# A change to a kernel

A Trainium2 kernel in Tile. Each change is traced through the code before it is run; then its result is given, and at the end why.

## The kernel

This version passes the check below. Parts that the changes do not touch are left out, as marked.

~~~python
from contextlib import ExitStack
import numpy as np
import concourse.bass as bass
import concourse.tile as tile
from concourse import mybir
from concourse.masks import make_identity
from concourse._compat import with_exitstack
F32 = mybir.dt.float32
FR = mybir.dt.float32r
BF = mybir.dt.bfloat16
AF = mybir.ActivationFunctionType
ALU = mybir.AluOpType
AX = mybir.AxisListType
# ... lines 14 to 19 stand in the diff
    x_in = a["x"]
    B, S, D = x_in.shape
    NT = S // P
    H, DH = 16, 64
    depth = a["L0_ffn_Wqkv"].shape[0]
# ... lines 25 to 32 stand in the diff
        return pst.tile([P, 512], F32, tag="tr", name=name)
    def so_bank(name):
        return pso.tile([P, 512], F32, tag="so", name=name)
    ident = cp.tile([P, P], F32, tag="ident", name="ident")
    make_identity(nc, ident)
    def split(hi, lo, src, hi_eng=None):
        if hi_eng is nc.vector:
            nc.vector.tensor_copy(hi, src)
        else:
            nc.scalar.copy(hi, src)
        nc.vector.tensor_tensor(out=lo, in0=src, in1=hi, op=ALU.subtract)
    def mm3(out, lh, ll, rh, rl, start=True, stop=True):
        nc.tensor.matmul(out, lhsT=lh, rhs=rh, start=start, stop=False)
        nc.tensor.matmul(out, lhsT=lh, rhs=rl, start=False, stop=False)
        nc.tensor.matmul(out, lhsT=ll, rhs=rh, start=False, stop=stop)
    wp = ctx.enter_context(tc.tile_pool(name="wp", bufs=2))
    stg = ctx.enter_context(tc.tile_pool(name="stg", bufs=2))
    wk = ctx.enter_context(tc.tile_pool(name="wk", bufs=2))
    pools = {}
    def load_split(pool, shape, srcs, tag, name, bufs):
        hi = pool.tile(shape, FR, tag=tag + "h", name=name + "h", bufs=bufs)
        lo = pool.tile(shape, FR, tag=tag + "l", name=name + "l", bufs=bufs)
        n = int(np.prod(shape[1:]))
        raw = stg.tile([P, 768], F32, tag="raw", name=name + "r")
        rv = raw[: shape[0], :n]
# ... lines 58 to 65 stand in the diff
            for sl, src in srcs:
                nc.gpsimd.tensor_tensor(out=lo[sl], in0=rv[sl], in1=hi[sl], op=ALU.subtract)
        return hi, lo
    mhalf = cp.tile([P, 1], F32, tag="mhalf", name="mhalf")
    nc.gpsimd.memset(mhalf, -0.5)
    def rsqrt(dst, src):
        sh = list(src.shape)
        e = mhalf
# ... lines 74 to 81 stand in the diff
        mv = wk.tile([P, NT, 2], F32, tag="lnmv", name=name + "mv")
        for t in range(NT):
            nc.vector.bn_stats(out=st[:, t, :], in_=pt[:, t * P : (t + 1) * P])
        for t in range(NT):
            nc.vector.bn_aggr(out=mv[:, t, :], in_=st[:, t, :])
        rs = wk.tile([P, NT, 1], F32, tag="lnrs", name=name + "rs")
        nc.vector.tensor_scalar(out=rs, in0=mv[:, :, 1:2], scalar1=EPS, scalar2=None, op0=ALU.add)
        rsqrt(rs, rs)
        tn = wk.tile([P, NT, P], F32, tag="xn", name=name + "tn")
        for t in range(NT):
            nc.vector.tensor_scalar(
                out=tn[:, t, :],
                in0=pt[:, t * P : (t + 1) * P],
                scalar1=mv[:, t, 0:1],
                scalar2=rs[:, t, :],
                op0=ALU.subtract,
# ... lines 98 to 105 stand in the diff
    X = cp.tile([P, B, S + 1], F32, tag="X", name="X")
    nc.gpsimd.memset(X[64:P, :, 0:1], 0.0)
    def put_x(b, src0, src1):
        nc.vector.tensor_copy(X[0:64, b, 0:S], src0)
        nc.vector.tensor_copy(X[64:P, b, 1 : S + 1], src1)
    def add_x(b, src):
        nc.vector.tensor_tensor(out=X[0:64, b, 0:S], in0=X[0:64, b, 0:S], in1=src[0:64], op=ALU.add)
# ... lines 113 to 120 stand in the diff
        hf = DH // 2
        for j, nm in ((0, "L0_ffn_q_scale"), (2, "L0_ffn_k_scale")):
            src = a[nm][l : l + 1, :]
            nc.sync.dma_start(out=sc[:, j, :], in_=src.broadcast_to([P, DH]))
            nc.sync.dma_start(out=sc[:, j + 1, 0:hf], in_=src[:, hf:DH].broadcast_to([P, hf]))
            nc.sync.dma_start(out=sc[:, j + 1, hf:DH], in_=src[:, 0:hf].broadcast_to([P, hf]))
        tl = wp.tile([P, 4, NT, DH], F32, tag="tl", name=f"tl{l}")
        for j in range(4):
            nc.gpsimd.tensor_tensor(
# ... lines 130 to 328 stand in the diff
        )
        xh = wk.tile([P, S], FR, tag="yh", name="xh" + n0)
# ... lines 331 to 357 stand in the diff
            )
    xT = cp.tile([P, B, S], F32, tag="xT", name="xT")
    def load_xT():
        for b in range(B):
            xt = wk.tile([P, NT, P], F32, tag="ge", name=f"xt{b}")
            nc.sync.dma_start(out=xt, in_=x_in[b].rearrange("(t p) d -> p t d", p=P))
            pt = tr_bank(f"ptx{b}")
            for t in range(NT):
                nc.tensor.transpose(pt[:, t * P : (t + 1) * P], xt[:, t, :], ident)
            nc.scalar.copy(xT[:, b, :], pt)
    def new_x(b, acc, nm):
        z = wk.tile([P, S], F32, tag="ge", name="z" + nm)
        nc.vector.tensor_tensor(out=z, in0=xT[:, b, :], in1=acc, op=ALU.add)
        pc = to_chan(layer_norm_tok(z, nm), nm)
        nc.scalar.copy(xT[:, b, :], pc)
    def stage_a(ap):
        Wh = {}
        for n in "qkvg":
            for h2 in range(2):
                src = a["L0_attn_W" + n][:, h2 * 512 : h2 * 512 + 512]
                Wh[n, h2] = load_split(ap, [P, 512], [(slice(None), src)], f"A{n}{h2}", f"A{n}{h2}", 1)
        wo = ap.tile([P, 8, P], F32, tag="Awo", name="Awo")
        nc.sync.dma_start(out=wo, in_=a["L0_attn_Wo"].rearrange("(c p) m -> p c m", p=P))
# ... lines 381 to 383 left out
        nc.sync.dma_start(out=ba, in_=a["L0_attn_ba"].unsqueeze(0).broadcast_to([P, H]))
# ... lines 385 to 388 left out
        nc.vector.tensor_scalar(out=gn, in0=gn, scalar1=0.5, scalar2=None, op0=ALU.mult)
# ... lines 390 to 392 left out
        cb = ap.tile([P, 2, P], BF, tag="Acb", name="Acb")
        nc.vector.tensor_copy(cb[:, 0, :], ident)
# ... lines 395 to 398 left out
        nselb = ap.tile([48, H], BF, tag="Anselb", name="Anselb")
        nc.vector.tensor_copy(nselb, nsel)
        nselp = ap.tile([48, H, 64], BF, tag="Anselp", name="Anselp")
        nc.vector.tensor_copy(nselp, nsel.unsqueeze(2).to_broadcast([48, H, 64]))
        for b in range(B):
            nb = f"A{b}"
            xh = wk.tile([P, S], FR, tag="yh", name="xh" + nb)
            xl = wk.tile([P, S], FR, tag="yl", name="xl" + nb)
            split(xh, xl, xT[:, b, :])
            pz = tr_bank("pz" + nb)[:, 0 : NT * H]
# ... lines 409 to 412 left out
            z = ap.tile([P, NT, H], F32, tag="Az", name="z" + nb, bufs=2)
            nc.vector.tensor_tensor(
                out=z,
                in0=pz.rearrange("p (t h) -> p t h", t=NT),
                in1=ba.unsqueeze(1).to_broadcast([P, NT, H]),
                op=ALU.add,
            )
            e = ap.tile([P, NT, H], F32, tag="Ae", name="e" + nb, bufs=2)
            nc.scalar.activation(e, z, AF.Abs)
            nc.scalar.activation(e, e, AF.Exp, scale=-1.0)
            nc.scalar.activation(e, e, AF.Ln, bias=1.0)
            sp = ap.tile([P, NT * H], F32, tag="Asp", name="sp" + nb, bufs=2)
            nc.vector.scalar_tensor_tensor(
                out=sp.rearrange("p (t h) -> p t h", t=NT), in0=z, scalar=0.0, in1=e, op0=ALU.max, op1=ALU.add
            )
            pc = tr_bank("pc" + nb)
            nc.tensor.matmul(pc[:, 0:64], lhsT=tri, rhs=sp, start=True, stop=True)
            nc.tensor.matmul(pc[:, 64:128], lhsT=ones, rhs=sp, start=True, stop=True)
            c = ap.tile([P, NT, H], F32, tag="Ac", name="c" + nb, bufs=2)
            nc.vector.tensor_copy(c, pc[:, 0:64].rearrange("p (t h) -> p t h", t=NT))
            kd = ap.tile([P, NT, H], F32, tag="Akd", name="kd" + nb, bufs=2)
            nc.vector.tensor_tensor(out=kd, in0=c, in1=pc[:, 64:128].rearrange("p (t h) -> p t h", t=NT), op=ALU.subtract)
            nc.scalar.activation(kd, kd, AF.Exp)
            cs = ap.tile([P, NT, 3, H], BF, tag="Acs", name="cs" + nb, bufs=2)
            rr = ap.tile([P, NT, H], F32, tag="Ae", name="rr" + nb, bufs=2)
            nc.vector.tensor_copy(cs[:, :, 0, :], c)
            nc.vector.tensor_tensor(out=rr, in0=c, in1=cs[:, :, 0, :], op=ALU.subtract)
            nc.vector.tensor_copy(cs[:, :, 1, :], rr)
            nc.vector.tensor_tensor(out=rr, in0=rr, in1=cs[:, :, 1, :], op=ALU.subtract)
            nc.vector.tensor_copy(cs[:, :, 2, :], rr)
            pct = pst.tile([P, 1024], BF, tag="tr", name="pct" + nb)[0:48, 0:S]
            for t in range(NT):
                nc.tensor.transpose(pct[:, t * P : (t + 1) * P], cs[:, t].rearrange("p s h -> p (s h)"), idb)
            cT = ap.tile([48, S], BF, tag="AcT", name="cT" + nb, bufs=2)
            nc.vector.tensor_copy(cT, pct)
            acc = so_bank("acc" + nb)
            for h2 in range(2):
                v = ap.tile([P, NT, 512], F32, tag="Av", name=f"v{nb}{h2}", bufs=2)
                for t in range(NT):
                    pv = mm_bank(f"pv{nb}{h2}{t}")
                    ts = slice(t * P, (t + 1) * P)
                    mm3(pv, xh[:, ts], xl[:, ts], *Wh["v", h2])
                    nc.scalar.copy(v[:, t, :], pv)
                oS = ap.tile([P, 4, S], F32, tag="AoS", name=f"oS{nb}{h2}", bufs=2)
                mv = ap.tile([P, 4, 2], F32, tag="Amv", name=f"mv{nb}{h2}", bufs=2)
                for p in range(4):
                    pr = h2 * 4 + p
                    nm = f"{nb}{pr}"
                    qk = []
                    for n in "qk":
                        wh, wl = Wh[n, h2]
                        pq = mm_bank(f"p{n}{nm}")
                        mm3(pq, wh[:, p * P : (p + 1) * P], wl[:, p * P : (p + 1) * P], xh, xl)
                        th = ap.tile([P, S], F32, tag="Ath", name=f"th{n}{nm}", bufs=2)
                        nc.scalar.activation(th, pq, AF.Tanh, scale=0.5)
                        q = ap.tile([P, S], F32, tag="A" + n, name=f"{n}{nm}", bufs=2)
                        nc.vector.scalar_tensor_tensor(out=q, in0=th, scalar=1.0, in1=pq, op0=ALU.add, op1=ALU.mult)
                        qk.append(q)
                    q, k = qk
                    pe = mm_bank(f"pe{nm}")
                    nc.tensor.matmul(
                        pe, lhsT=nselp[:, 2 * pr : 2 * pr + 2, :].rearrange("k e d -> k (e d)"), rhs=cT, start=True, stop=True
                    )
                    eb = ap.tile([P, S], F32, tag="Aeb", name=f"eb{nm}", bufs=2)
                    nc.scalar.activation(eb, pe, AF.Exp)
                    qd = ap.tile([P, S], F32, tag="Aqd", name=f"qd{nm}", bufs=2)
                    nc.gpsimd.tensor_tensor(out=qd, in0=q, in1=eb, op=ALU.mult)
                    pk = tr_bank(f"pk{nm}")
                    for t in range(NT - 1):
                        nc.tensor.transpose(pk[:, t * P : (t + 1) * P], k[:, t * P : (t + 1) * P], ident)
                    kt = ap.tile([P, NT - 1, 2, 64], F32, tag="Akt", name=f"kt{nm}", bufs=1)
                    nc.vector.tensor_tensor(
                        out=kt,
                        in0=pk[:, 0 : 3 * P].rearrange("p (t e d) -> p t e d", t=3, e=2),
                        in1=kd[:, 0:3, 2 * pr : 2 * pr + 2].unsqueeze(3).to_broadcast([P, 3, 2, 64]),
                        op=ALU.mult,
                    )
                    pu = tr_bank(f"pu{nm}")
# ... lines 491 to 499 left out
                    st = ap.tile([P, NT - 1, 64], F32, tag="Ast", name=f"st{nm}", bufs=1)
                    nc.vector.tensor_copy(st[:, 0, :], pu[:, 0:64])
# ... lines 502 to 510 left out
                    po = so_bank(f"po{nm}")
                    for e2 in range(2):
                        h = 2 * pr + e2
                        rows = slice(e2 * 64, e2 * 64 + 64)
# ... lines 515 to 525 left out
                        dk = ap.tile([P, NT, P], F32, tag="Adk", name=f"dk{nm}{e2}", bufs=2)
                        for t in range(NT):
                            nc.scalar.activation(dk[:, t, :], pd[:, t * P : (t + 1) * P], AF.Exp, bias=c[:, t, h : h + 1])
                        ps = so_bank(f"ps{nm}{e2}")
                        for t in range(NT):
                            ts = slice(t * P, (t + 1) * P)
                            nc.tensor.matmul(ps[:, ts], lhsT=k[rows, ts], rhs=q[rows, ts], start=True, stop=True)
                        nc.vector.tensor_tensor(out=dk, in0=ps.rearrange("p (t i) -> p t i", t=NT), in1=dk, op=ALU.mult)
                        for t in range(NT):
                            ts = slice(t * P, (t + 1) * P)
# ... lines 536 to 549 left out
                pg = tr_bank("pgn" + nm)
                nc.tensor.matmul(pg[:, 0:4], lhsT=blk, rhs=mv[:, :, 0], start=True, stop=True)
                gs = ap.tile([P, 4, 4], F32, tag="Ags", name="gs" + nm, bufs=2)
                mh, t0, t1, sc = (gs[:, j, :] for j in range(4))
# ... lines 554 to 563 left out
                for p in range(4):
                    pr = h2 * 4 + p
                    nm = f"{nb}{pr}"
                    wh, wl = Wh["g", h2]
# ... lines 568 to 579 left out
    def stage_b(ap):
        SK = a["ctx_1024"].shape[1]
        BK = B * SK
        raw = ap.tile([P, 4, P], F32, tag="Braw", name="Braw")
# ... lines 584 to 591 left out
        pt = tr_bank("Bpt")
        nc.tensor.transpose(pt[:, 0:BK], raw[0:BK, 0, :], ident[0:BK, 0:BK])
        nc.tensor.transpose(pt[:, P : 2 * P], raw[:, 2, :], ident)
        nc.tensor.transpose(pt[:, 2 * P : 3 * P], raw[:, 3, :], ident)
        T = ap.tile([P, 3, P], F32, tag="BT", name="BT")
        nc.scalar.copy(T[:, 0, 0:BK], pt[:, 0:BK])
        nc.scalar.copy(T[:, 1:3, :], pt[:, P : 3 * P].rearrange("p (c n) -> p c n", c=2))
        ctxT, W2T, W3T = T[:, 0, 0:BK], T[:, 1, :], T[:, 2, :]
        pk = tr_bank("Bpk")
        nc.tensor.matmul(pk[:, 0:BK], lhsT=W2T, rhs=ctxT, start=True, stop=True)
        kT = ap.tile([P, BK], F32, tag="BkT", name="BkT")
        nc.vector.tensor_scalar(out=kT, in0=pk[:, 0:BK], scalar1=bb[:, 1:2], scalar2=None, op0=ALU.add)
        pm = tr_bank("Bpm")
        nc.tensor.matmul(pm[:, 0:BK], lhsT=raw[:, 1, :], rhs=kT, start=True, stop=True)
        nc.tensor.matmul(pm[0:1, P : P + BK], lhsT=bb[:, 0:1], rhs=kT, start=True, stop=True)
# ... lines 607 to 610 left out
        pw = tr_bank("Bpw")
        cw = ap.tile([SK, B, P], F32, tag="Bcw", name="Bcw")
        for b in range(B):
            nc.tensor.matmul(pw[0:SK, b * P : (b + 1) * P], lhsT=ctxT[:, b * SK : (b + 1) * SK], rhs=W3T, start=True, stop=True)
        nc.vector.tensor_copy(cw, pw[0:SK, 0 : B * P].rearrange("p (b n) -> p b n", b=B))
        for b in range(B):
            nm = f"B{b}"
            pq = tr_bank("pq" + nm)[:, 0 : NT * SK].rearrange("p (t k) -> p t k", t=NT)
# ... lines 619 to 623 left out
            mx = ap.tile([P, NT], F32, tag="Bmx", name="mx" + nm, bufs=2)
            nc.vector.tensor_reduce(out=mx, in_=pq, op=ALU.max, axis=AX.X)
            e = ap.tile([P, NT, SK], F32, tag="Be", name="e" + nm, bufs=2)
            nc.vector.tensor_tensor(out=e, in0=pq, in1=mx.unsqueeze(2).to_broadcast([P, NT, SK]), op=ALU.subtract)
            nc.scalar.activation(e, e, AF.Exp, scale=1.0 / 32.0)
            su = ap.tile([P, NT], F32, tag="Bsu", name="su" + nm, bufs=2)
            nc.vector.tensor_reduce(out=su, in_=e, op=ALU.add, axis=AX.X)
            nc.vector.reciprocal(su, su)
            nc.vector.tensor_tensor(out=e, in0=e, in1=su.unsqueeze(2).to_broadcast([P, NT, SK]), op=ALU.mult)
            pp = tr_bank("pp" + nm)
            for t in range(NT):
                nc.tensor.transpose(pp[0:SK, t * P : (t + 1) * P], e[:, t, :], ident)
            pT = ap.tile([SK, S], F32, tag="BpT", name="pT" + nm, bufs=2)
            nc.scalar.copy(pT, pp[0:SK, :])
            py = mm_bank("py" + nm)
            nc.tensor.matmul(py, lhsT=cw[:, b, :], rhs=pT, start=True, stop=True)
            new_x(b, py, nm)
    load_xT()
    if "A" in stages:
        with tc.tile_pool(name="apool", bufs=1) as ap:
            stage_a(ap)
    if "B" in stages:
        with tc.tile_pool(name="bpool", bufs=1) as ap:
# ... lines 647 to 659 stand in the diff
            nc.vector.tensor_tensor(out=z[0:64], in0=X[0:64, b, 0:S], in1=xT[0:64, b, :], op=ALU.add)
            nc.vector.tensor_tensor(out=z[64:P], in0=X[64:P, b, 1 : S + 1], in1=xT[64:P, b, :], op=ALU.add)
        else:
            z = xT[:, b, :]
        tn = layer_norm_tok(z, f"z{b}")
        nc.sync.dma_start(out=a["out"][b].rearrange("(t p) d -> p t d", p=P), in_=tn)
def constants():
    f = np.float32
    half = np.arange(0, 64, 2, dtype=f)
    inv_freq = (f(1.0) / np.power(f(10000.0), half / f(64), dtype=f)).astype(f)
    t = np.arange(512, dtype=f)
    fr = (t[:, None] * inv_freq[None, :]).astype(f)
    base = ((half + f(0.4 * 64)) / f(1.4 * 64)).astype(f)
    power = ((t - f(256)) / f(16)).astype(f)
    sc = np.power(base[None, :], power[:, None], dtype=f)
    inv = (f(1.0) / sc).astype(f)
    cos, sin = np.cos(fr), np.sin(fr)
    cat = lambda u, v: np.concatenate([u, v], -1)
    tabs = np.stack(
        [
            cat(cos * sc, cos * sc) * f(8.0),
            cat(-sin * sc, sin * sc) * f(8.0),
            cat(cos * inv, cos * inv),
            cat(-sin * inv, sin * inv),
# ... lines 684 to 701 stand in the diff
            (k[:, None] <= k[None, :]).astype(f),
            np.ones((128, 128), f),
            (k[:, None] // 64 == k[None, :] // 64).astype(f) / f(64),
            np.where(k[:, None] <= k[None, :], f(0), f(NEG)).astype(f),
        ],
        axis=1,
    )
    nsel = -(np.arange(48)[:, None] % 16 == np.arange(16)[None, :]).astype(f)
    return {"c_tabs": tabs, "c_mask": mask, "c_att": np.ascontiguousarray(att), "c_nsel": nsel}
_INS = [
    "x",
    "ctx_1024",
    "L0_attn_Wq",
    "L0_attn_Wk",
    "L0_attn_Wv",
    "L0_attn_Wg",
    "L0_attn_Wa",
    "L0_attn_ba",
    "L0_attn_Wo",
    "L0_attn_gn_w",
    "L0_attn_gn_b",
# ... lines 723 to 727 left out
    "L0_ffn_Wqkv",
    "L0_ffn_q_scale",
    "L0_ffn_k_scale",
    "L0_ffn_Wo",
# ... lines 732 to 738 left out
def kernel(**inputs):
# ... lines 740 to 742 left out
    data = {n: np.ascontiguousarray(inputs[n]) for n in _INS}
# ... lines 744 to 753 left out
~~~

## The check

Each version is built for the chip and then run in the instruction-level simulator with its race detector on. The run must end, and the outputs must be finite and agree with the reference within bounds. A version can fail by a data race, a semaphore race, a deadlock, NaN or inf, wrong values, a read of memory that it has not written, or a refusal by the build. The simulator fills memory that was never written with NaN and refuses most reads of bytes that still belong to an earlier tile. Tile gives a tile its slot at its first write; tiles of one tag take their slots in the order in which the code first writes them, while other ready work may be reordered; a deadlock over slots is found when the kernel is built.

## Change 1, to the kernel above

~~~diff
--- before.py
+++ after.py
@@ -14,6 +14,7 @@
 PSUM = bass.MemoryType.PSUM
 P = 128
 NEG = -1e30
+FC = (0, 114, 227)
 @with_exitstack
 def kernel_body(ctx, tc, a, stages="ABC"):
     nc = tc.nc
@@ -25,8 +26,11 @@
     EPS = 1e-5
     cp = ctx.enter_context(tc.tile_pool(name="cp", bufs=1))
     psm = ctx.enter_context(tc.tile_pool(name="psm", bufs=3, space=PSUM))
+    psf = ctx.enter_context(tc.tile_pool(name="psf", bufs=1, space=PSUM))
     pst = ctx.enter_context(tc.tile_pool(name="pst", bufs=2, space=PSUM))
-    pso = ctx.enter_context(tc.tile_pool(name="pso", bufs=3, space=PSUM))
+    pso = ctx.enter_context(tc.tile_pool(name="pso", bufs=2, space=PSUM))
+    def f_bank(name):
+        return psf.tile([P, 512], F32, tag="f", name=name)
     def mm_bank(name):
         return psm.tile([P, 512], F32, tag="mm", name=name)
     def tr_bank(name):
@@ -58,8 +62,8 @@
         if len(shape) == 3:
             rv = rv.rearrange("p (c n) -> p c n", c=shape[1])
         for sl, src in srcs:
-            nc.gpsimd.dma_start(out=hi[sl], in_=src)
             nc.sync.dma_start(out=rv[sl], in_=src)
+        nc.scalar.copy(hi, rv)
         if len(shape) == 2:
             nc.gpsimd.tensor_tensor(out=lo, in0=rv, in1=hi, op=ALU.subtract)
         else:
@@ -74,8 +78,8 @@
         while len(e.shape) < len(sh):
             e = e.unsqueeze(2)
         nc.gpsimd.tensor_tensor(out=dst, in0=src, in1=e.to_broadcast(sh), op=ALU.pow)
-    def layer_norm_tok(src, name):
-        pt = tr_bank(name + "pt")
+    def layer_norm_tok(src, name, bank=None):
+        pt = (bank or tr_bank)(name + "pt")
         for t in range(NT):
             nc.tensor.transpose(pt[:, t * P : (t + 1) * P], src[:, t * P : (t + 1) * P], ident)
         st = wk.tile([P, NT, 6], F32, tag="lnst", name=name + "st")
@@ -98,8 +102,8 @@
                 op1=ALU.mult,
             )
         return tn
-    def to_chan(tn, name):
-        pt = tr_bank(name + "pc")
+    def to_chan(tn, name, bank=None):
+        pt = (bank or tr_bank)(name + "pc")
         for t in range(NT):
             nc.tensor.transpose(pt[:, t * P : (t + 1) * P], tn[:, t, :], ident)
         return pt
@@ -113,8 +117,24 @@
         nc.vector.tensor_tensor(out=X[64:P, b, 1 : S + 1], in0=X[64:P, b, 1 : S + 1], in1=src[64:P], op=ALU.add)
     tabs = cp.tile([P, 4, NT, DH], F32, tag="tabs", name="tabs")
     nc.sync.dma_start(out=tabs, in_=a["c_tabs"])
-    msk = cp.tile([P, 2, P], F32, tag="msk", name="msk")
+    msk = cp.tile([P, 2, 64], F32, tag="msk", name="msk")
     nc.sync.dma_start(out=msk, in_=a["c_mask"])
+    mskb = cp.tile([P, 2, 64], BF, tag="mskb", name="mskb")
+    nc.vector.tensor_copy(mskb, msk)
+    identb = cp.tile([P, P], BF, tag="identb", name="identb")
+    nc.vector.tensor_copy(identb, ident)
+    vdp = ctx.enter_context(tc.tile_pool(name="vdp", bufs=2, space=bass.MemoryType.DRAM))
+    def load_half(W, l, h2):
+        wqkv = a["L0_ffn_Wqkv"][l]
+        for j, n in enumerate("qkv"):
+            c0 = j * 1024 + h2 * 512
+            W[n, h2] = load_split(wp, [P, 512], [(slice(None), wqkv[:, c0 : c0 + 512])], "w" + n, f"w{n}{l}{h2}", 2)
+    def load_wo(W, l, h2):
+        wo = wp.tile([P, 4, P], F32, tag="wo", name=f"wo{l}{h2}")
+        nc.sync.dma_start(
+            out=wo, in_=a["L0_ffn_Wo"][l, h2 * 512 : h2 * 512 + 512].rearrange("(c p) m -> p c m", p=P)
+        )
+        W["o", h2] = wo
     def load_layer(l):
         W = {}
         sc = wp.tile([P, 4, DH], F32, tag="sc", name=f"sc{l}")
@@ -130,199 +150,206 @@
                 out=tl[:, j], in0=tabs[:, j], in1=sc[:, j : j + 1, :].to_broadcast([P, NT, DH]), op=ALU.mult
             )
         W["tl"] = tl
-        wqkv = a["L0_ffn_Wqkv"][l]
-        for h2 in range(2):
-            for j, n in enumerate("qkv"):
-                c0 = j * 1024 + h2 * 512
-                W[n, h2] = load_split(wp, [P, 512], [(slice(None), wqkv[:, c0 : c0 + 512])], "w" + n, f"w{n}{l}{h2}", 2)
-            wo = a["L0_ffn_Wo"][l].rearrange("(f u x e d) m -> f x d u e m", f=2, u=2, x=2, e=2)
-            hi = wp.tile([P, 4, P], FR, tag="woh", name=f"woh{l}{h2}", bufs=2)
-            lo = wp.tile([P, 4, P], FR, tag="wol", name=f"wol{l}{h2}", bufs=2)
-            raw = stg.tile([P, 768], F32, tag="raw", name=f"wor{l}{h2}")
-            rv = raw[:, :512].rearrange("p (c n) -> p c n", c=4)
-            for x in range(2):
-                for u in range(2):
-                    sl = slice(x * 64, x * 64 + 64)
-                    nc.gpsimd.dma_start(out=hi[sl, 2 * u : 2 * u + 2], in_=wo[h2, x, :, u])
-                    nc.sync.dma_start(out=rv[sl, 2 * u : 2 * u + 2], in_=wo[h2, x, :, u])
-            nc.gpsimd.tensor_tensor(out=lo, in0=rv, in1=hi, op=ALU.subtract)
-            W["o", h2] = (hi, lo)
         bi = wp.tile([P, 16], F32, tag="bi", name=f"bi{l}")
         nc.gpsimd.memset(bi, 0.0)
         b1 = a["L0_ffn_b1"][l]
         for c in range(6):
-            n0 = (c // 3) * 341 + (c % 3) * 114
-            w = 114 if c % 3 < 2 else 113
-            nc.sync.dma_start(out=bi[:w, c : c + 1], in_=b1[n0 : n0 + w].unsqueeze(1))
+            n0 = (c // 3) * 341 + FC[c % 3]
+            nc.sync.dma_start(out=bi[:114, c : c + 1], in_=b1[n0 : n0 + 114].unsqueeze(1))
         for j, nm in ((6, "L0_ffn_b2"), (7, "L0_ffn_ln_g"), (8, "L0_ffn_ln_b")):
             nc.sync.dma_start(out=bi[:, j : j + 1], in_=a[nm][l].unsqueeze(1))
         W["bi"] = bi
         W["1"] = load_split(wp, [P, 682], [(slice(None), a["L0_ffn_W1"][l])], "w1", f"w1{l}", 2)
         w2 = a["L0_ffn_W2"][l]
-        W["2"] = load_split(
-            wp,
-            [114, 3, P],
-            [
-                ((slice(0, 114), slice(0, 2)), w2[0:228].rearrange("(c p) m -> p c m", p=114)),
-                ((slice(0, 113), 2), w2[228:341]),
-            ],
-            "w2",
-            f"w2{l}",
-            2,
-        )
+        w2t = wp.tile([114, 3, P], F32, tag="w2", name=f"w2{l}")
+        nc.sync.dma_start(out=w2t[:, 0:2], in_=w2[0:228].rearrange("(c p) m -> p c m", p=114))
+        nc.gpsimd.memset(w2t[0:1, 2], 0.0)
+        nc.sync.dma_start(out=w2t[1:114, 2], in_=w2[228:341])
+        W["2"] = w2t
         return W
-    def sum64(dst, src, name):
-        hs = pools["c"].tile([P, 8, 32], F32, tag="hs", name=name)
-        nc.gpsimd.tensor_tensor(out=hs, in0=src[:, :, 0:32], in1=src[:, :, 32:64], op=ALU.add)
-        nc.vector.tensor_reduce(out=dst, in_=hs, op=ALU.add, axis=AX.X)
-    def attn(l, b, W):
+    NKB, NVB = 3, 3
+    ring = {}
+    def setup_attn():
+        ck = pools["c"]
+        ring["kb"] = [ck.tile([P, 4, 2, P], F32, tag=f"kb{i}", name=f"kb{i}", bufs=1) for i in range(NKB)]
+        ring["vb"] = [ck.tile([P, 4, 2, 256], F32, tag=f"vb{i}", name=f"vb{i}", bufs=1) for i in range(NVB)]
+        for z in ring["kb"] + ring["vb"]:
+            nc.gpsimd.memset(z, 0.0)
+        ring["i"] = 0
+        nc.scalar.preload_act_table_set("natural_log_exp_and_others")
+    def prep(l, b, bst):
         n0 = f"{l}{b}"
         yh = wk.tile([P, S], FR, tag="yh", name="yh" + n0)
         yl = wk.tile([P, S], FR, tag="yl", name="yl" + n0)
         split(yh, yl, X[:, b, 0:S])
+        bst["y"] = (yh, yl)
+    def unit(l, b, h2, t, W, bst):
+        ck = pools["c"]
+        n0 = f"{l}{b}"
+        nm = f"{n0}{h2}{t}"
+        ts = slice(t * P, (t + 1) * P)
+        yh, yl = bst["y"]
         tl = W["tl"]
-        for h2 in range(2):
-            kT = pools["c"].tile([P, 4, 32 + S], F32, tag="kT", name=f"kT{n0}{h2}")
-            nc.gpsimd.memset(kT[:, :, 0:32], 0.0)
-            oTh = pools["c"].tile([P, 4, S], FR, tag="oTh", name=f"oTh{n0}{h2}")
-            oTl = pools["c"].tile([P, 4, S], FR, tag="oTl", name=f"oTl{n0}{h2}", bufs=1)
-            vprev = None
-            for t in range(NT):
-                nm = f"{n0}{h2}{t}"
-                ts = slice(t * P, (t + 1) * P)
-                rots = []
-                for j, n in enumerate("qk"):
-                    ps = mm_bank(f"p{n}{nm}")
-                    wh, wl = W[n, h2]
-                    mm3(ps, yh[:, ts], yl[:, ts], wh, wl)
-                    sq = pools["c"].tile([P, 512], F32, tag="sq", name=f"sq{n}{nm}")
-                    nc.scalar.activation(sq, ps, AF.Square)
-                    n2 = pools["c"].tile([P, 8], F32, tag="n2", name=f"n2{n}{nm}", bufs=4)
-                    sum64(n2, sq.rearrange("p (h d) -> p h d", d=DH), f"q2{n}{nm}")
-                    r = pools["c"].tile([P, 8], F32, tag="r", name=f"r{n}{nm}", bufs=4)
-                    nc.vector.tensor_scalar(out=n2, in0=n2, scalar1=1e-24, scalar2=None, op0=ALU.max)
-                    rsqrt(r, n2)
-                    qn = pools["c"].tile([P, 8, DH], F32, tag="qn", name=f"qn{n}{nm}")
-                    nc.vector.tensor_tensor(
-                        out=qn,
-                        in0=ps.rearrange("p (h d) -> p h d", d=DH),
-                        in1=r.unsqueeze(2).to_broadcast([P, 8, DH]),
-                        op=ALU.mult,
-                    )
-                    t1 = pools["c"].tile([P, 8, DH], F32, tag="t1", name=f"t1{n}{nm}")
-                    nc.vector.tensor_tensor(
-                        out=t1, in0=qn, in1=tl[:, 2 * j, t : t + 1, :].to_broadcast([P, 8, DH]), op=ALU.mult
-                    )
-                    t2 = pools["c"].tile([P, 8, DH], F32, tag="t2", name=f"t2{n}{nm}")
-                    for z in range(2):
-                        o = slice(32 * z, 32 * z + 32)
-                        i = slice(32 - 32 * z, 64 - 32 * z)
-                        nc.vector.tensor_tensor(
-                            out=t2[:, :, o],
-                            in0=qn[:, :, i],
-                            in1=tl[:, 2 * j + 1, t : t + 1, o].to_broadcast([P, 8, 32]),
-                            op=ALU.mult,
-                        )
-                    nc.gpsimd.tensor_tensor(out=t1, in0=t1, in1=t2, op=ALU.add)
-                    pt = tr_bank(f"pt{n}{nm}")
-                    for p in range(4):
-                        nc.tensor.transpose(pt[:, p * P : (p + 1) * P], t1[:, 2 * p : 2 * p + 2, :].rearrange("p h d -> p (h d)"), ident)
-                    if n == "q":
-                        qT = pools["c"].tile([P, 4, P], F32, tag="qT", name=f"qT{nm}")
-                        dst = qT
-                    else:
-                        dst = kT[:, :, 32 + t * P : 32 + (t + 1) * P]
-                    nc.scalar.copy(dst, pt.rearrange("p (a n) -> p a n", a=4))
-                pv = mm_bank(f"pv{nm}")
-                wh, wl = W["v", h2]
-                mm3(pv, yh[:, ts], yl[:, ts], wh, wl)
-                v = pools["c"].tile([P, 512], F32, tag="v", name=f"v{nm}", bufs=3)
-                nc.scalar.copy(v, pv)
-                vs = pools["c"].tile([P, 512], F32, tag="vs", name=f"vs{nm}")
-                if t == 0:
-                    nc.gpsimd.memset(vs[0:32], 0.0)
+        if t == 0:
+            bst[h2] = {
+                "oT": ck.tile([P, 4, S], F32, tag="oT", name=f"oT{n0}{h2}"),
+                "vd": vdp.tile([S, 2, 256], F32, tag="vd", name=f"vd{n0}{h2}"),
+            }
+        st = bst[h2]
+        oT, vd = st["oT"], st["vd"]
+        kb = ring["kb"][ring["i"] % NKB]
+        vb = ring["vb"][ring["i"] % NVB]
+        ring["i"] += 1
+        n2 = ck.tile([P, 2, 8], F32, tag="n2", name=f"n2{nm}", bufs=3)
+        ts_ = []
+        for j, n in enumerate("qk"):
+            ps = mm_bank(f"p{n}{nm}")
+            wh, wl = W[n, h2]
+            mm3(ps, yh[:, ts], yl[:, ts], wh, wl)
+            sq = ck.tile([P, 512], F32, tag="sq", name=f"sq{n}{nm}")
+            nc.scalar.activation(sq, ps, AF.Square)
+            nc.vector.tensor_reduce(out=n2[:, j], in_=sq.rearrange("p (h d) -> p h d", d=DH), op=ALU.add, axis=AX.X)
+            psv = ps.rearrange("p (h d) -> p h d", d=DH)
+            t1 = ck.tile([P, 8, DH], F32, tag="t1", name=f"t1{n}{nm}", bufs=6)
+            nc.vector.tensor_tensor(
+                out=t1, in0=psv, in1=tl[:, 2 * j, t : t + 1, :].to_broadcast([P, 8, DH]), op=ALU.mult
+            )
+            t2 = ck.tile([P, 8, DH], F32, tag="t2", name=f"t2{n}{nm}")
+            nc.vector.tensor_tensor(
+                out=t2.rearrange("p h (z d) -> p h z d", z=2),
+                in0=psv.rearrange("p h (z d) -> p h z d", z=2)[:, :, ::-1, :],
+                in1=tl[:, 2 * j + 1, t : t + 1, :].rearrange("p o (z d) -> p o z d", z=2).to_broadcast([P, 8, 2, 32]),
+                op=ALU.mult,
+            )
+            nc.gpsimd.tensor_tensor(out=t1, in0=t1, in1=t2, op=ALU.add)
+            ts_.append(t1)
+        pv = mm_bank(f"pv{nm}")
+        wh, wl = W["v", h2]
+        mm3(pv, yh[:, ts], yl[:, ts], wh, wl)
+        v = ck.tile([P, 2, 256], F32, tag="v", name=f"v{nm}")
+        nc.scalar.copy(
+            v.rearrange("p e (a d) -> p e a d", a=4), pv.rearrange("p (a e d) -> p e a d", a=4, e=2)
+        )
+        nc.sync.dma_start(out=vd[ts], in_=v)
+        nc.vector.tensor_scalar(out=n2, in0=n2, scalar1=1e-24, scalar2=None, op0=ALU.max)
+        r = ck.tile([P, 2, 8], F32, tag="r", name=f"r{nm}", bufs=3)
+        nc.scalar.activation(r, n2, AF.Ln)
+        nc.scalar.activation(r, r, AF.Exp, scale=-0.5)
+        u = ck.tile([P, 2, 8], F32, tag="u", name=f"u{nm}", bufs=3)
+        nc.vector.scalar_tensor_tensor(out=u, in0=n2, scalar=-0.5, in1=r, op0=ALU.mult, op1=ALU.mult)
+        nc.vector.tensor_tensor(out=u, in0=u, in1=r, op=ALU.mult)
+        nc.vector.scalar_tensor_tensor(out=r, in0=u, scalar=1.5, in1=r, op0=ALU.add, op1=ALU.mult)
+        for j in range(2):
+            nc.gpsimd.tensor_tensor(
+                out=ts_[j], in0=ts_[j], in1=r[:, j].unsqueeze(2).to_broadcast([P, 8, DH]), op=ALU.mult
+            )
+        yield
+        for hp in range(2):
+            r0 = hp * 64
+            own = vd[ts, hp, :].rearrange("(w r) c -> r w c", r=32)
+            nc.sync.dma_start(out=vb[r0 + 32 : r0 + 64, :, hp, :], in_=own)
+            if t == 0:
+                nc.gpsimd.memset(vb[r0 : r0 + 32, 0, hp, :], 0.0)
+                nc.sync.dma_start(
+                    out=vb[r0 : r0 + 32, 1:4, hp, :], in_=vd[0:96, hp, :].rearrange("(w r) c -> r w c", r=32)
+                )
+            else:
+                prev = vd[t * P - 32 : t * P + 96, hp, :].rearrange("(w r) c -> r w c", r=32)
+                nc.sync.dma_start(out=vb[r0 : r0 + 32, :, hp, :], in_=prev)
+        qT = ck.tile([P, 4, P], F32, tag="qT", name=f"qT{nm}")
+        for j, n in enumerate("qk"):
+            t1 = ts_[j]
+            pt = tr_bank(f"pt{n}{nm}")
+            for p in range(4):
+                nc.tensor.transpose(
+                    pt[:, p * P : (p + 1) * P], t1[:, 2 * p : 2 * p + 2, :].rearrange("p h d -> p (h d)"), ident
+                )
+            ptv = pt.rearrange("p (a n) -> p a n", a=4)
+            if n == "q":
+                nc.scalar.copy(qT, ptv)
+            else:
+                for hp in range(2):
+                    r_ = slice(hp * 64, hp * 64 + 64)
+                    nc.scalar.copy(kb[r_, :, hp, :], ptv[r_])
+        yield
+        sb = so_bank(f"s{nm}")
+        sv = sb.rearrange("p (a e k) -> p a e k", a=4, e=2)
+        mt = 0 if t == 0 else 1
+        nc.tensor.matmul(
+            sb.rearrange("p (a k) -> p a k", a=8),
+            lhsT=identb,
+            rhs=mskb[:, mt : mt + 1, :].to_broadcast([P, 8, 64]),
+            start=True,
+            stop=False,
+            skip_group_check=True,
+        )
+        for p in range(4):
+            for w in range(4):
+                rows = slice(32 * w, 32 * w + 32)
+                lq = qT[:, p, rows]
+                if w > 0:
+                    parts = [(sv[rows, p, :, :], kb[:, p, :, 32 * w - 32 : 32 * w + 32])]
                 else:
-                    nc.sync.dma_start(out=vs[0:32], in_=vprev[96:128])
-                nc.sync.dma_start(out=vs[32:128], in_=v[0:96])
-                vprev = v
-                sb = so_bank(f"s{nm}")
-                sv = sb.rearrange("p (a w k) -> p a w k", a=4, w=2)
-                for p in range(4):
-                    for w in range(2):
-                        for hp in range(2):
-                            for lw in range(2):
-                                g = hp * 2 + lw
-                                q0 = (2 * w + lw) * 32
-                                nc.tensor.matmul(
-                                    sv[g * 32 : g * 32 + 32, p, w, :],
-                                    lhsT=qT[hp * 64 : hp * 64 + 64, p, q0 : q0 + 32],
-                                    rhs=kT[hp * 64 : hp * 64 + 64, p, t * P + q0 : t * P + q0 + 64],
-                                    start=True,
-                                    stop=True,
-                                )
-                sm = pools["c"].tile([P, 4, P], F32, tag="sm", name=f"sm{nm}")
-                mt = 0 if t == 0 else 1
-                nc.vector.tensor_tensor(
-                    out=sm,
-                    in0=sb.rearrange("p (a k) -> p a k", a=4),
-                    in1=msk[:, mt : mt + 1, :].to_broadcast([P, 4, P]),
-                    op=ALU.add,
+                    parts = [(sv[rows, p, :, 32:64], kb[:, p, :, 0:32])]
+                    if t > 0:
+                        parts.append((sv[rows, p, :, 0:32], st["kprev"][:, p, :, 96:128]))
+                for o, rh in parts:
+                    nc.tensor.matmul(o, lhsT=lq, rhs=rh, start=False, stop=True, skip_group_check=True)
+        st["kprev"] = kb
+        s8 = sb.rearrange("p (a k) -> p a k", a=8)
+        sm = ck.tile([P, 8, 64], F32, tag="sm", name=f"sm{nm}")
+        mx = ck.tile([P, 8], F32, tag="mx", name=f"mx{nm}")
+        nc.vector.tensor_reduce(out=mx, in_=s8, op=ALU.max, axis=AX.X, negate=True)
+        for h in range(8):
+            nc.scalar.activation(sm[:, h, :], s8[:, h, :], AF.Exp, bias=mx[:, h : h + 1])
+        hs = ck.tile([P, 8, 32], F32, tag="hs", name=f"hs{nm}")
+        nc.gpsimd.tensor_tensor(out=hs, in0=sm[:, :, 0:32], in1=sm[:, :, 32:64], op=ALU.add)
+        su = ck.tile([P, 8], F32, tag="su", name=f"su{nm}")
+        nc.vector.tensor_reduce(out=su, in_=hs, op=ALU.add, axis=AX.X)
+        nc.vector.reciprocal(su, su)
+        yield
+        pp = tr_bank(f"pp{nm}")
+        for p in range(4):
+            nc.tensor.transpose(
+                pp[:, p * P : (p + 1) * P], sm[:, 2 * p : 2 * p + 2, :].rearrange("p e k -> p (e k)"), ident
+            )
+        pT = ck.tile([P, 4, P], F32, tag="pT", name=f"pT{nm}")
+        nc.scalar.copy(pT, pp.rearrange("p (a n) -> p a n", a=4))
+        yield
+        ob = so_bank(f"o{nm}")
+        ov = ob.rearrange("p (a e d) -> p a e d", a=4, e=2)
+        for w in range(4):
+            rows = slice(32 * w, 32 * w + 32)
+            for p in range(4):
+                nc.tensor.matmul(
+                    ov[rows, p], lhsT=pT[:, p, rows], rhs=vb[:, w, :, p * 64 : p * 64 + 64], start=True, stop=True
                 )
-                mx = pools["c"].tile([P, 8], F32, tag="mx", name=f"mx{nm}")
-                smv = sm.rearrange("p a (w k) -> p (a w) k", w=2)
-                nc.vector.tensor_reduce(out=mx, in_=smv, op=ALU.max, axis=AX.X)
-                nc.vector.tensor_tensor(out=smv, in0=smv, in1=mx.unsqueeze(2).to_broadcast([P, 8, 64]), op=ALU.subtract)
-                nc.scalar.activation(sm, sm, AF.Exp)
-                su = pools["c"].tile([P, 8], F32, tag="su", name=f"su{nm}")
-                sum64(su, smv, f"sh{nm}")
-                ri = pools["c"].tile([P, 4, 2], F32, tag="ri", name=f"ri{nm}")
-                nc.vector.reciprocal(ri.rearrange("p a w -> p (a w)"), su)
-                pp = tr_bank(f"pp{nm}")
-                for p in range(4):
-                    nc.tensor.transpose(pp[:, p * P : (p + 1) * P], sm[:, p, :], ident)
-                pT = pools["c"].tile([P, 4, P], F32, tag="pT", name=f"pT{nm}")
-                nc.scalar.copy(pT, pp.rearrange("p (a n) -> p a n", a=4))
-                os_ = pools["c"].tile([P, 2, 4, DH], F32, tag="os", name=f"os{nm}")
-                for w in range(2):
-                    ob = so_bank(f"o{nm}{w}")
-                    ov = ob[:, 0:256].rearrange("p (a d) -> p a d", a=4)
-                    for p in range(4):
-                        for hp in range(2):
-                            for lw in range(2):
-                                g = hp * 2 + lw
-                                vv = v if lw == 1 else vs
-                                hd = 2 * p + hp
-                                nc.tensor.matmul(
-                                    ov[g * 32 : g * 32 + 32, p, :],
-                                    lhsT=pT[w * 64 : w * 64 + 64, p, g * 32 : g * 32 + 32],
-                                    rhs=vv[w * 64 : w * 64 + 64, hd * 64 : hd * 64 + 64],
-                                    start=True,
-                                    stop=True,
-                                )
-                    nc.vector.tensor_tensor(
-                        out=os_[:, w],
-                        in0=ov,
-                        in1=ri[:, :, w : w + 1].to_broadcast([P, 4, DH]),
-                        op=ALU.mult,
-                    )
-                po = tr_bank(f"po{nm}")
-                pov = po.rearrange("p (u e w k) -> p u e w k", u=2, e=2, w=2)
-                for w in range(2):
-                    for u in range(2):
-                        nc.tensor.transpose(
-                            pov[:, u, :, w, :], os_[:, w, 2 * u : 2 * u + 2, :].rearrange("p a d -> p (a d)"), ident
-                        )
-                pov4 = po.rearrange("p (c k) -> p c k", c=4)
-                split(oTh[:, :, ts], oTl[:, :, ts], pov4)
-            wh, wl = W["o", h2]
-            pw = mm_bank(f"pw{n0}{h2}")
+        os_ = ck.tile([P, 8, DH], F32, tag="os", name=f"os{nm}")
+        nc.vector.tensor_tensor(
+            out=os_,
+            in0=ob.rearrange("p (h d) -> p h d", h=8),
+            in1=su.unsqueeze(2).to_broadcast([P, 8, DH]),
+            op=ALU.mult,
+        )
+        yield
+        po = tr_bank(f"po{nm}")
+        for p in range(4):
+            nc.tensor.transpose(
+                po[:, p * P : (p + 1) * P], os_[:, 2 * p : 2 * p + 2, :].rearrange("p h d -> p (h d)"), ident
+            )
+        nc.scalar.copy(oT[:, :, ts], po.rearrange("p (c k) -> p c k", c=4))
+        if t == NT - 1:
+            pw = f_bank(f"pw{n0}{h2}")
             for c in range(4):
-                mm3(pw, wh[:, c, :], wl[:, c, :], oTh[:, c, :], oTl[:, c, :], start=(c == 0), stop=(c == 3))
+                nc.tensor.matmul(pw, lhsT=W["o", h2][:, c, :], rhs=oT[:, c, :], start=(c == 0), stop=(c == 3))
             add_x(b, pw)
+        yield 1
     def ffn(l, b, W):
         n0 = f"f{l}{b}"
         bi = W["bi"]
-        pc = to_chan(layer_norm_tok(X[:, b, 0:S], n0), n0)
+        tn = layer_norm_tok(X[:, b, 0:S], n0, f_bank)
+        yield
+        pc = to_chan(tn, n0, f_bank)
         xn = wk.tile([P, S], F32, tag="ge", name="xn" + n0)
         nc.vector.tensor_scalar(
             out=xn, in0=pc, scalar1=bi[:, 7:8], scalar2=bi[:, 8:9], op0=ALU.mult, op1=ALU.add
@@ -331,27 +358,27 @@
         xl = wk.tile([P, S], FR, tag="yl", name="xl" + n0)
         split(xh, xl, xn)
         wh, wl = W["1"]
-        w2h, w2l = W["2"]
-        hh, hl = [], []
+        gt = pools["c"].tile([114, 3, S], F32, tag="gt", name="gt" + n0, bufs=1)
+        w2t = W["2"]
+        hid = []
+        yield
         for c in range(3):
-            w = 114 if c < 2 else 113
-            n1 = c * 114
-            pa = mm_bank(f"pa{n0}{c}")[:w]
-            pg = mm_bank(f"pg{n0}{c}")[:w]
-            for ps, o in ((pg, 341 + n1), (pa, n1)):
-                mm3(ps, wh[:, o : o + w], wl[:, o : o + w], xh, xl)
-            ge = wk.tile([P, S], F32, tag="ge", name=f"ge{n0}{c}")[:w]
-            nc.scalar.activation(ge, pg, AF.Gelu, bias=bi[:w, 3 + c : 4 + c])
-            nc.vector.scalar_tensor_tensor(out=ge, in0=pa, scalar=bi[:w, c : c + 1], in1=ge, op0=ALU.add, op1=ALU.mult)
-            gh = pools["c"].tile([P, S], FR, tag="gh", name=f"gh{n0}{c}", bufs=3)[:w]
-            gl = pools["c"].tile([P, S], FR, tag="gl", name=f"gl{n0}{c}", bufs=3)[:w]
-            split(gh, gl, ge)
-            hh.append(gh)
-            hl.append(gl)
-        py = mm_bank(f"py{n0}")
+            pa = f_bank(f"pa{n0}{c}")[:114]
+            pg = f_bank(f"pg{n0}{c}")[:114]
+            for ps, o in ((pg, 341 + FC[c]), (pa, FC[c])):
+                mm3(ps, wh[:, o : o + 114], wl[:, o : o + 114], xh, xl)
+            nc.scalar.activation(gt[:, c, :], pg, AF.Identity, bias=bi[:114, 3 + c : 4 + c])
+            h = pools["c"].tile([114, S], F32, tag="hid", name=f"hid{n0}{c}", bufs=3)
+            nc.scalar.activation(h, pa, AF.Identity, bias=bi[:114, c : c + 1])
+            hid.append(h)
+            yield
+        ge = nc.scalar.activation(gt, gt, AF.Gelu)
+        with tc.issue_after(ge.ins), tc.high_priority():
+            nc.scalar.preload_act_table_set("natural_log_exp_and_others")
+        py = f_bank(f"py{n0}")
         for c in range(3):
-            w = 114 if c < 2 else 113
-            mm3(py, w2h[:w, c, :], w2l[:w, c, :], hh[c], hl[c], start=(c == 0), stop=(c == 2))
+            nc.gpsimd.tensor_tensor(out=hid[c], in0=hid[c], in1=gt[:, c, :], op=ALU.mult)
+            nc.tensor.matmul(py, lhsT=w2t[:, c, :], rhs=hid[c], start=(c == 0), stop=(c == 2))
         for sl, o in ((slice(0, 64), 0), (slice(64, P), 1)):
             nc.vector.scalar_tensor_tensor(
                 out=X[sl, b, o : o + S], in0=py[sl], scalar=bi[sl, 6:7], in1=X[sl, b, o : o + S], op0=ALU.add, op1=ALU.add
@@ -647,13 +674,53 @@
             stage_b(ap)
     if "C" in stages:
         pools["c"] = ctx.enter_context(tc.tile_pool(name="ck", bufs=2))
+        setup_attn()
         for b in range(B):
             put_x(b, xT[0:64, b, :], xT[64:P, b, :])
-        for l in range(depth):
-            W = load_layer(l)
-            for b in range(B):
-                attn(l, b, W)
-                ffn(l, b, W)
+        units = [(l, b, h2, t) for l in range(depth) for b in range(B) for h2 in range(2) for t in range(NT)]
+        Ws, bsts, live, ffns = {}, {}, [], []
+        Ws[0] = load_layer(0)
+        for h2 in range(2):
+            load_half(Ws[0], 0, h2)
+            load_wo(Ws[0], 0, h2)
+        n = len(units)
+        order = (3, 2, 4, 3, 2)
+        for i in range(n + 5):
+            for o in order:
+                if not 0 <= i - o < n:
+                    continue
+                g = live[i - o]
+                if next(g, 0) == 1:
+                    l, b, h2, t = units[i - o]
+                    if t == NT - 1:
+                        if b == B - 1 and l + 1 < depth:
+                            load_wo(Ws[l + 1], l + 1, h2)
+                        if h2 == 1:
+                            ffns.append(ffn(l, b, Ws[l]))
+            if i < n:
+                l, b, h2, t = units[i]
+                if i == 0:
+                    bsts[l, b] = {}
+                    prep(l, b, bsts[l, b])
+                g = unit(l, b, h2, t, Ws[l], bsts[l, b])
+                live.append(g)
+                next(g)
+                if t == NT - 1 and b == B - 1 and l + 1 < depth:
+                    if h2 == 0:
+                        Ws[l + 1] = load_layer(l + 1)
+                    load_half(Ws[l + 1], l + 1, h2)
+            if i + 1 < n and units[i + 1][2:] == (0, 0):
+                l, b = units[i + 1][:2]
+                bsts[l, b] = {}
+                prep(l, b, bsts[l, b])
+            if ffns:
+                try:
+                    next(ffns[0])
+                except StopIteration:
+                    ffns.pop(0)
+        while ffns:
+            for _ in ffns.pop(0):
+                pass
     for b in range(B):
         if "C" in stages:
             z = wk.tile([P, S], F32, tag="ge", name=f"z{b}")
@@ -684,18 +751,12 @@
         ]
     ).astype(f)
     tabs = np.ascontiguousarray(tabs.reshape(4, 4, 128, 64).transpose(2, 0, 1, 3))
-    mask = np.zeros((2, 128, 2, 64), f)
-    for m in range(2):
-        for g in range(4):
-            lw = g % 2
-            for i in range(32):
-                for w in range(2):
-                    j = np.arange(64)
-                    bad = (j > i + 32) | (j < i)
-                    if m == 0 and lw == 0 and w == 0:
-                        bad = bad | (j < 32)
-                    mask[m, g * 32 + i, w, bad] = NEG
-    mask = np.ascontiguousarray(mask.transpose(1, 0, 2, 3).reshape(128, 2, 128))
+    mask = np.zeros((128, 2, 64), f)
+    j = np.arange(64)
+    for i in range(128):
+        bad = (j > i % 32 + 32) | (j < i % 32)
+        mask[i, 1, bad] = NEG
+        mask[i, 0, bad | ((j < 32) & (i < 32))] = NEG
     k = np.arange(128)
     att = np.stack(
         [
~~~

### Trace

1. Hunks in order.
 - `FC = (0, 114, 227)`: FFN chunk starts.
 - Pools: `psf` (1 bank, tag "f") added, `pso` cut from 3 to 2 banks.
 - `load_split`: the casting DMA is replaced by `nc.scalar.copy(hi, rv)`.
 - `layer_norm_tok` and `to_chan` take a bank function.
 - `msk` [P,2,64]; new `mskb`, `identb` (BF); DRAM pool `vdp`, tag "vd", `bufs=2`.
 - `load_half`, `load_wo`; `w2` becomes fp32 with an overlapping third chunk.
 - `attn` becomes `setup_attn`, `prep` and the generator `unit`, with rings `kb`, `vb` and tags t1, v, r, u, oT.
 - `ffn` becomes a generator on `f_bank`, with `gt` and `hid`.
 - The driver interleaves units and FFNs; the mask constant is reshaped.

2. PSUM: 3 + 1 + 2 + 2 = 8 banks of 2 KiB per partition, exactly the 8 that the Trainium skill's PSUM page gives. SBUF in bytes, taking B=4: cp 22036; wp 24576+4096+2048+8192+128+10912+3072 = 53024; stg 6144; wk about 16704; ck 12288 (kb) + 24576 (vb) + 16384 (oT) + 12288 (t1) + 43008 (sq, t2, v, qT, sm, pT, os, hs, gt, hid; see step 3) + about 704.

3. Correction of the ck sum: sq, t2, v, qT, sm, pT, os are 7 × 4096 = 28672; hs 2048; gt 6144; hid 6144; together 43008. The ck total is 109248 and the grand total 207156, against about 208 KiB. It fits, more than 5,000 bytes under.

4. `load_split`: for `[P, 512]` and `[P, 682]`, `rv` is fully loaded by `nc.sync.dma_start(out=rv[sl], in_=src)` before the copy. `hi` is rounded on ScalarE, then `lo = rv - hi`. Both tiles are written whole. Closed.

5. FFN chunks: chunk 2 covers hidden 227..340, so hidden 227 appears twice. `nc.gpsimd.memset(w2t[0:1, 2], 0.0)` zeroes the duplicate's row, and rows 1..113 get `w2[228:341]`, 113 rows. The last W1 column is 341+227+114 = 682. Closed.

6. Can the single "f" bank deadlock? `pg` is written first and `pa` second. `pa` needs `pg` released; its only reader, the Identity into `gt`, depends on nothing from `pa`. `pt` of the layer norm is read out before the first yield. No cycle.

7. Stage timing of unit u: the first `next` at i=u. With `order = (3, 2, 4, 3, 2)` it gets two at u+2 (vb/qT/kb, scores), two at u+3 (pp, PV) and one at u+4, which yields 1. That is six yields for six calls. `kb[u%3]` is written at u+2, read as `kprev` at u+3 and rewritten at u+5. `vb[u%3]` is written at u+2, read at u+3 and rewritten at u+5. `t1` has at most 4 live tiles against 6 slots. No stale ring read.

8. Scores: the mask matmul starts the bank over all 512 columns with start=True, setting the written bits; the score matmuls use start=False and add. For w=0, t=0 only columns 32:64 receive scores and 0:32 stay masked. `kb[r_, :, hp, :]` fills only its diagonal half, the rest being zero from `setup_attn`, so the two heads separate correctly. Softmax subtracts the max through the negated bias. This closes.

9. The rotary part reads halves swapped by `::-1`, three free dims, as the removed z loop did. Norm: `r = exp(-0.5 ln n2)`, u = -0.5·n2·r·r, r = (u+1.5)r, a Newton step for the inverse root. `r` commutes with the table product. Closed.

10. Which head does each V column block hold? `pv` columns come from the projection as head·64+d, with head 0..7. The copy is
 `v.rearrange("p e (a d) -> p e a d", a=4), pv.rearrange("p (a e d) -> p a e d", a=4, e=2)`.
 The destination view has shape [128, 2, 4, 64]; the source view has [128, 4, 2, 64]. Neither view permutes axes: each walks its 512 columns in ascending order. Streamed by element, block n of `pv` lands in block n of `v`. Head 1 lands at v[:, 0, 64:128]; head 2 at v[:, 0, 128:192]; head 4 at v[:, 1, 0:64]. So v[:, e, a] holds head 4e+a.

11. Does a consumer expect that order? `own = vd[ts, hp, :]` puts half hp into rows r0.. of `vb[..., hp, :]`, and the PV matmul reads `vb[:, w, :, p * 64 : p * 64 + 64]`. Its weights `pT[:, p, rows]` come from `sm[:, 2 * p : 2 * p + 2, :]`, heads 2p and 2p+1. So pair p, half hp must hold head 2p+hp. For p=0, hp=1 head 1 is needed and head 4 is there; for p=1, hp=0 head 2 is needed and head 1 is there; for p=2, hp=1 head 5 is needed and head 6 is there. Only heads 0 and 7 agree (p=3, hp=1: 4+3 = 7). Six of the eight heads per half take another head's values.

12. Could a later line undo the permutation? `os_` is viewed as (h d), transposed by pairs, and `wo` is loaded as `"(c p) m -> p c m"`, natural head order. Nothing re-permutes, so the values are finite but wrong. The two views also differ in shape with equal element count, so a builder that compares shapes would refuse the copy instead. The Trainium skill does not say; the access patterns themselves are legal on ScalarE.

13. Order of FFN against the next layer's `prep`. With u the last unit of (l,b), `ffn` takes calls at u+4..u+9, the last one adding into X. `prep(l+1,b)` comes at i = u+8(B-1). For B=4 that is u+24, safe. For B=2 it is u+8, before the final add, giving stale X. B is not printed, so this is possible only, and it too gives wrong values.

14. Weights: `load_half(Ws[l+1], ..., h2)` follows the last projection of that half; `load_wo` follows its last use at stage 5. The `yh` slots alternate between `prep` and `ffn` with their readers already issued. DRAM `vd` is written in stage 0, read two iterations later, and is a tracked tile. No cycle or race appears.

15. Ranking: the V head permutation of steps 10 and 11 holds on every schedule, from the first unit. Its likely form is finite outputs outside the bounds; a refusal over unequal view shapes is the alternative. The B-dependent ordering comes second. Wrong values are forecast.

Verdict before the run: it gives wrong values (chance of passing: 4 in 100).

### Result

The version deadlocked.

~~~text
DeadlockException: Deadlock detected!
Tile bi2_12459 (needed by I-12460, InstMemset from kernel.py::154) is waiting for a slot of tag 'bi' of pool 'wp' (bufs=2); all of that tag's slots are held by bi0_4123, bi1_7838.
Tile xhA2_2009 (needed by I-2011, InstTensorCopy from kernel.py::46) is waiting for a slot of tag 'yh' of pool 'wk' (bufs=2); all of that tag's slots are held by xhA0_203, xhA1_1106.
Tile w22_12476 (needed by I-12478, InstMemset from kernel.py::166) is waiting for a slot of tag 'w2' of pool 'wp' (bufs=2); all of that tag's slots are held by w20_4140, w21_7855.
Tile wo10_8362 (needed by I-8363, InstDMACopy from kernel.py::134) is waiting for a slot of tag 'wo' of pool 'wp' (bufs=2); all of that tag's slots are held by wo00_4162, wo01_4182.
Tile wq10h_7859 (needed by I-7863, InstTensorCopy from kernel.py::66) is waiting for a slot of tag 'wqh' of pool 'wp' (bufs=2); all of that tag's slots are held by wq00h_4144, wq01h_4164.
Tile tl2_12454 (needed by I-12455, InstTensorTensor from kernel.py::149) is waiting for a slot of tag 'tl' of pool 'wp' (bufs=2); all of that tag's slots are held by tl0_4118, tl1_7833.
Tile wv10r_7873 (needed by I-7874, InstDMACopy from kernel.py::65) is waiting for a slot of tag 'raw' of pool 'stg' (bufs=2); all of that tag's slots are held by wk10r_7867, wq10r_7861.
Tile wk10h_7865 (needed by I-7869, InstTensorCopy from kernel.py::66) is waiting for a slot of tag 'wkh' of pool 'wp' (bufs=2); all of that tag's slots are held by wk00h_4150, wk01h_4170.
Tile sc4_21689 (needed by I-21690, InstDMACopy from kernel.py::144) is waiting for a slot of tag 'sc' of pool 'wp' (bufs=2); all of that tag's slots are held by sc2_12447, sc3_17068.
Tile psA041_751 (needed by I-752, InstMatmult from kernel.py::559) is waiting for a slot of tag 'so' of pool 'pso' (bufs=2); all of that tag's slots are held by accA0_242, poA04_721.
[cut]
~~~

## Trying a fix

The message's root is `psA041` in `stage_a`: tag 'so', cut from 3 slots to 2 by the change, is full with `accA0` and `poA04`. `acc` stays open over both `h2` passes. In pass 1 `psA040` likely takes the other slot and frees it, `poA04` takes it and stays open over both `e2`, then `psA041` needs a third. The other printed waits, such as `xhA2` for tag 'yh', likely follow from that one; the list is cut. With this nesting three tiles live at once, yet all 8 banks are given out, so a third 'so' slot on top of them would exceed PSUM. Tag 'f' is idle before stage C, so `acc` moves there. Pairs 0 to 3 got by on two slots, likely before `acc` was first written.

~~~diff
--- before.py
+++ after.py
@@ -473,5 +473,5 @@
             cT = ap.tile([48, S], BF, tag="AcT", name="cT" + nb, bufs=2)
             nc.vector.tensor_copy(cT, pct)
-            acc = so_bank("acc" + nb)
+            acc = f_bank("acc" + nb)
             for h2 in range(2):
                 v = ap.tile([P, NT, 512], F32, tag="Av", name=f"v{nb}{h2}", bufs=2)
~~~

Stage A then needs two 'so' banks, `po` and one `ps`, and one 'f' bank, which the next batch's `acc` takes once the previous one has been read. PSUM stays at 8 banks. `xhA2` shows B of at least 3, so step 13's stale X is excluded. The view that step 10 quotes for V does not match the version's line, so its wrong heads weigh little. Stage C, not yet run, may still hide a race or a value error. Chance of passing: 77 in 100.

The patched version passed the check.

The run confirms that three `so` tiles were too many for two slots; that `acc` is first written after pairs 0 to 3, and `poA04` after `psA040`, rests on left-out lines. The patched version passed and was not run on a chip. The patch cures the fault and keeps the whole change. With one bank, the next batch's `acc` waits for the previous one's last read. Moving `acc` to `mm_bank` is another possible place, not run.

## Why change 1 failed

The check says that a slot goes to a tile at its first write; the tile then holds it until its last use. So a tag needs as many slots as it has tiles that must be alive together at the deepest nesting, in every stage that draws on it. Before the change, `pso` with `bufs=3` gave each of `acc`, `po` and `ps` a slot.

On a chip. The build stops while the instructions are being ordered, so no program exists and nothing reaches a chip.

The trace in hindsight. Step 2's sum of 8 banks is right, but the step did not count how many `so` tiles live together. Step 6 tested only the new tag `f`, and step 14's closing claim that no cycle appears is false for `so`. No step visited the callers of `so_bank` in `stage_a`, where `acc = so_bank("acc" + nb)` stands before the loop with `po = so_bank(f"po{nm}")`, and that before the loop with `ps = so_bank(f"ps{nm}{e2}")`. That nesting, printed beside a count cut to 2, was enough to make a deadlock over `so` the first suspect, although the writes of `acc` are not printed.

The patched version keeps the V copy and agrees with the reference. So the placement in step 10 (head 4e+a), the mismatch that step 11 draws from it, and step 12's wrong values or refused copy are false, and step 15's ranking falls with them. Step 11's requirement that pair p, half hp hold head 2p+hp stands, and so does step 12's remark that no later line permutes the heads; the run shows that the copy meets the requirement.

Step 13's case of two batches is excluded, since the message shows at least three; `prep` then comes at u+16 or later, after the FFN's last call at u+9. The patched version has the same driver.

To carry over. When a change takes a buffer from a shared pool, find every caller of that tag, including in stages the diff leaves alone, and count the tiles that must be alive together at the deepest nesting. A total that fits in eight banks does not show that each tag has enough slots.
